# A change to a kernel

A Trainium2 kernel in raw Bass. Each change is traced through the code before it is run; then its result is given, and at the end why.

## The inputs

From the reference program:

~~~python
kernel_name = 'mk_decoder_postln_d1_seqx_r8_7f6edc'
~~~

The reference program's inputs, by name, type and shape:

~~~text
x: float32 [8, 256, 128]
ctx_1024: float32 [8, 512, 128]
L0_attn_W_DKV: float32 [128, 32]
L0_attn_W_UK: float32 [32, 128]
L0_attn_W_UV: float32 [32, 128]
L0_attn_W_UQ: float32 [128, 128]
L0_attn_W_O: float32 [128, 128]
L0_xattn_w_q: float32 [128, 128]
L0_xattn_w_k: float32 [128, 128]
L0_xattn_w_v: float32 [128, 128]
L0_xattn_w_o: float32 [128, 128]
L0_ffn_Wg: float32 [128, 8]
L0_ffn_W1: float32 [8, 128, 256]
L0_ffn_W2: float32 [8, 256, 128]
~~~

## The kernel

This version passes the check below. Parts that the changes do not touch are left out, as marked.

~~~python
from contextlib import ExitStack
import concourse.bass as bass
from concourse import mybir
F32 = mybir.dt.float32
F32R = mybir.dt.float32r
BF16 = mybir.dt.bfloat16
ALU = mybir.AluOpType
ACT = mybir.ActivationFunctionType
AX = mybir.AxisListType
P = 128
B, T, D = 8, 256, 128
TC = 512
H, HD = 16, 8
E, HID = 8, 256
QT = T // P
NT = B * QT
SCALE = float(HD) ** -0.5
LN_EPS = 1e-5
TOPW_EPS = 1e-8
BT = 4
BLOCKS = NT // BT
GATE_TILES = ((0, 12), (12, 16))
MASKED = -1e30
KV = 512
VW = 32
ROW_M = 4 * HD
class Phase:
# ... lines 28 to 32 left out
        self.G = 4 * batches_per_step
        self.S = B // batches_per_step
# ... lines 35 to 40 left out
        self.at = {"K": (0, 2), "Q": (1, 0), "V": (4, 3)} if causal else {"V": (1, 2), "K": (3, 0), "Q": (3, 2)}
# ... lines 42 to 44 left out
        self.x_before = {}
    def item(self, i, j):
        return i * self.G + (self.item0 + j)
    def units(self, i, j):
        return i * (self.G * self.UN) + (self.unit0 + j * self.UN)
# ... lines 50 to 83 left out
        for after, slot, name in ((2, 3, "ctx_T"), (3, 2, "out_proj"), (4, 3, "x_T")):
# ... lines 85 to 88 left out
    def count(self, i, main, nxt, prev):
        return sum(len(self.events(i, j, hh, main, nxt, prev)) for j in range(self.G) for hh in range(4))
    def x_start(self, i):
# ... lines 92 to 94 left out
        return i * full + (self.x_before[1] - full)
    def slots_of_step(self, i, main, nxt, prev, only=None):
        x, n = self.x_start(i), 0
        for j in range(self.G):
            for hh in range(4):
                evs = []
                for ev in self.events(i, j, hh, main, nxt, prev):
                    evs.append(ev + (x + n,))
                    n += 1
                if only is None or j == only:
                    yield j, hh, evs
def run_steps(eng, first, second, step, prepared=None):
    step(first, -1, False, first, None)
    if prepared:
        prepared()
    step(first, 0, True, first, None)
    with eng.Fori(1, first.S - 1) as i:
        step(first, i, True, first, first)
    step(first, first.S - 1, True, second, first)
    step(second, 0, True, second, first)
    with eng.Fori(1, second.S - 2) as i:
        step(second, i, True, second, second)
    step(second, second.S - 2, True, second, second)
    step(second, second.S - 1, True, None, second)
def count_events(first, second, x):
    for ph, other in ((first, None), (second, first)):
        for i in range(-1 if ph is first else 0, ph.S + (ph is second)):
# ... lines 122 to 124 left out
    return x
def run_blocks(eng, block):
    block(0, True, False)
    with eng.Fori(1, BLOCKS) as tb:
        block(tb, True, True)
    block(BLOCKS, False, True)
def wait(eng, sem, value):
    if not isinstance(value, int) or value > 0:
        eng.wait_ge(sem, value)
def decoder_layer(nc, x_tok_d, kvT_d, wdkvT_d, wuk_d, wuv_d, self_wq_d, self_wo_d,
                  cross_wq_d, cross_wk_d, cross_wv_d, cross_wo_d, wg_d, w1_d, w2_d, out_d):
    SELF = Phase(0, True, T, 2, 3, 0, 0, 0, 0, 0)
    items, units, banks = B * 4, B * 4 * SELF.UN, B * 4 * SELF.MB
    CROSS = Phase(1, False, TC, 1, 2, items, units, banks, SELF.S, B)
    XN = count_events(SELF, CROSS, 1)
    ALL_UNITS, ALL_BANKS = units + B * 4 * CROSS.UN, banks + B * 4 * CROSS.MB
    ctx = ExitStack()
    with ctx:
        def sb(name, shape, dt=F32):
            return ctx.enter_context(nc.sbuf_tensor(name, shape, dt))
        def pb(name, shape):
            return ctx.enter_context(nc.psum_tensor(name, shape, F32))
        def sem(name):
            return ctx.enter_context(nc.semaphore(name))
        x_tok = sb("x_tok", [P, NT, D])
        xT = sb("xT", [P, B * T])
        kvT = sb("kvT", [P, KV])
        w_self = sb("w_self", [P, 4, D])
        w_cross = sb("w_cross", [P, 4, D])
        w_lat = sb("w_lat", [32, 3, D])
        w_gate = sb("w_gate", [P, E])
        w1 = sb("w1", [P, E, HID])
        w1_hi = sb("w1_hi", [P, E * HID], F32R)
        w1_lo = sb("w1_lo", [P, E * HID], F32R)
        w2 = sb("w2", [P, E, 2, D])
# ... lines 160 to 164 left out
        k_stack = sb("k_stack", [P, 8192], F32R)
# ... lines 166 to 193 left out
        x_hi, x_lo = q_stack[:, 0:B * T], q_stack[:, B * T:2 * B * T]
        relu, sq = [probs[:, 0, n:n + 2048].rearrange("p (e c t) -> p e c t", e=2, c=2) for n in (0, 2048)]
        ps_s = pb("ps_s", [P, 2, 1024])
        ps_m = pb("ps_m", [P, 2, 512])
        ps_u = pb("ps_u", [P, 512])
        ps_x = pb("ps_x", [P, 512])
        k_scr = [nc.dram_tensor("k_scr_s", (SELF.S, 4, P, KV), F32).ap(),
                 nc.dram_tensor("k_scr_c", (CROSS.S, 4, P, KV), F32).ap()]
        q_scr = [nc.dram_tensor("q_scr_s", (SELF.S, 4, P, SELF.qcols), F32).ap(),
                 nc.dram_tensor("q_scr_c", (CROSS.S, 4, P, CROSS.qcols), F32).ap()]
        kv_loaded = sem("kv_loaded")
        taken = sem("taken")
        x_loaded = sem("x_loaded")
        lat_loaded = sem("lat_loaded")
        w_loaded = sem("w_loaded")
        ffn_loaded = sem("ffn_loaded")
        init_done = sem("init_done")
        q_stack_zero = sem("q_stack_zero")
        const_done = sem("const_done")
# ... lines 213 to 216 left out
        max_read = sem("max_read")
# ... lines 218 to 223 left out
        x_read = sem("x_read")
# ... lines 225 to 235 left out
        ffn_hi, ffn_lo = sem("ffn_hi"), sem("ffn_lo")
# ... lines 237 to 243 left out
        def apart(eng):
            eng.sem_inc(taken, 1)
        W = {SELF: w_self, CROSS: w_cross}
# ... lines 247 to 249 left out
        def q_view(ph, slot_item, hh, q0=0, q1=T):
            n = (4 * slot_item + hh) * T
            return q_stack[:, n + q0:n + q1]
        block = ctx.enter_context(nc.Block())
        @block.sync
        def _(sp):
            sp.dma_start(w_lat[:, 0, :], wdkvT_d).then_inc(lat_loaded, 16)
            sp.dma_start(w_lat[:, 1, :], wuk_d).then_inc(lat_loaded, 16)
            sp.dma_start(w_lat[:, 2, :], wuv_d).then_inc(lat_loaded, 16)
            sp.dma_start(kvT[:, :], kvT_d[0]).then_inc(kv_loaded, 16)
            def step(ph, i, main, nxt, prev, only=None):
                for j, hh, evs in ph.slots_of_step(i, main, nxt, prev, only):
                    for name, eph, ei, arg, x in evs:
                        if name == "max_T":
                            sp.wait_ge(x_read, x + 1)
                            c = (arg % eph.G) * 4 * T
                            sp.dma_start(q_stack[ROW_M:ROW_M + 1, c:c + 4 * T].bitcast(F32),
                                         mx_row[:, arg % 2, :].bitcast(F32)).then_inc(mx_loaded[arg % 2], 16)
                        if name in ("K", "Q"):
                            sp.wait_ge(x_read, x + 1)
                            apart(sp)
                            scr = (k_scr if name == "K" else q_scr)[eph.n][ei + arg]
                            parts, cols = (k_parts, KV) if name == "K" else (q_parts, eph.qcols)
                            order = "(rep hl) p k -> rep p hl k" if name == "K" else "(hl rep) p k -> rep p hl k"
                            dst = scr.rearrange(order, rep=2)
                            for rep in range(2):
                                sp.dma_start(dst[rep], parts[:, :, 0:cols].bitcast(F32))\
                                  .then_inc(k_spilled if name == "K" else q_spilled, 16)
                        if name == "V" and not (eph is CROSS and isinstance(ei, int) and ei + arg == CROSS.S - 1):
                            sp.wait_ge(x_full, x + 1)
                            apart(sp)
                            sp.dma_start(kvT[:, :], kvT_d[ei + (arg + eph.step0 + 1)]).then_inc(kv_loaded, 16)
                    if nxt and (j, hh) in ph.load_at:
                        slot = ph.load_at.index((j, hh))
                        nph, ni = (ph, i + 1) if nxt is ph else (nxt, 0)
                        if main:
                            sp.wait_ge(qk_done, ph.units(i, (slot + 1) * (ph.G // ph.slots)))
                            apart(sp)
                        elif slot == 0:
                            sp.wait_ge(const_done, 1)
                            sp.wait_ge(q_stack_zero, 1)
                        if slot == 0:
                            sp.wait_ge(k_spilled, (i + (2 + ph.step0)) * 32)
                            sp.wait_ge(q_spilled, (i + (2 + ph.step0)) * 32)
                            apart(sp)
                        for scr, stack, width in ((k_scr, k_stack, nph.keys), (q_scr, q_stack, T)):
                            if nph is SELF:
                                bb, h0 = slot // 2, (slot % 2) * 8
                                cols = 8 * width
                                src = scr[0][ni].rearrange("r (d h) k -> (r d) h k", d=HD)\
                                    [:, h0:h0 + 8, bb * width:(bb + 1) * width]
                            else:
                                cols = 4 * width
                                src = scr[1][ni, :, 32 * slot:32 * slot + 32, :]\
                                    .rearrange("r (d h) k -> r d (h k)", d=HD)
                            sp.dma_start(stack[0:4 * HD, slot * cols:(slot + 1) * cols].bitcast(F32), src)\
                              .then_inc(stack_loaded[nph.n][slot], 16)
            run_steps(sp, SELF, CROSS, step)
            out_v = out_d.rearrange("(b t p) d -> b p t d", t=4, p=P)
            with sp.Fori(0, 4) as tb:
                sp.wait_ge(fin_done, tb * 4 + 4)
                apart(sp)
                sp.dma_start(out_v[tb], res[:, :, :]).then_inc(stored, 16)
            sp.wait_ge(stored, 16 * 4)
        @block.gpsimd
        def _(pool):
            pool.memset(ident[:, :], 0.0).then_inc(init_done, 1)
            pool.memset(ident_b[:, :], 0.0).then_inc(init_done, 1)
            pool.memset(mask_b[:, :], 0.0).then_inc(init_done, 1)
            pool.memset(k_stack[:, :].bitcast(F32), 0.0).then_inc(init_done, 1)
            pool.memset(v_aug[:, :, :, :].rearrange("p a b c -> p (a b c)"), 0.0).then_inc(init_done, 1)
            pool.wait_ge(init_done, 5)
            for m in (ident, ident_b):
                pool.affine_select(out=m[:, :], in_=m[:, :], compare_op=ALU.not_equal, fill=1.0, base=0,
                                   pattern=[[-1, P]], channel_multiplier=1).then_inc(init_done, 1)
            pool.affine_select(out=mask_b[:, :], in_=mask_b[:, :], compare_op=ALU.is_ge, fill=MASKED, base=0,
                               pattern=[[-1, P]], channel_multiplier=1).then_inc(init_done, 1)
            pool.memset(v_aug[:, :, :, HD:HD + 1].rearrange("p a b c -> p (a b c)"), 1.0).then_inc(init_done, 1)
            pool.memset(gp[:, :, E:2 * E], -1.0).then_inc(init_done, 1)
            pool.memset(minus_half[:, :], -0.5).then_inc(init_done, 1)
            pool.wait_ge(init_done, 11)
            pool.memset(k_stack[ROW_M:ROW_M + 1, :].bitcast(F32), -1.0).then_inc(init_done, 1)
            pool.wait_ge(init_done, 12)
            pool.memset(top[:, :, :], -1.0).then_inc(const_done, 1)
            def inv_std(tiles, chain, base):
                apart(pool)
                pool.tensor_scalar(rstd[:, 0:tiles], mv[:, 0:tiles, 1], LN_EPS, 1.0, ALU.add, ALU.mult)\
                    .then_inc(chain, 1)
                pool.wait_ge(chain, base + 1)
                pool.tensor_tensor(rstd[:, 0:tiles], rstd[:, 0:tiles], minus_half[:, 0:tiles], ALU.pow)\
                    .then_inc(chain, 1)
                pool.wait_ge(chain, base + 2)
                apart(pool)
            def step(ph, i, main, nxt, prev, only=None):
                for j in range(ph.G) if only is None else (only,):
                    w = ph.item(i, j)
                    if j == 0 and main:
                        pool.wait_ge(x_read, ph.x_start(i))
                        wait(pool, pv_done, w)
                        apart(pool)
                        pool.tensor_scalar(v_aug[:, :, :, 0:HD],
                                           v_new[:, :, :].rearrange("p c (h d) -> p c h d", d=HD),
                                           1.0, 0.0, ALU.mult, ALU.add).then_inc(v_spread, 1)
                        pool.wait_ge(v_spread, i + (ph.step0 + 1))
                    if main and ph.causal:
                        pool.wait_ge(exp_done, ph.units(i, j + 1))
                        apart(pool)
                        pr = probs[:, j % 2, 0:2048].rearrange("p (b q) -> p b q", q=256)[:, :, 0:P]
                        pool.affine_select(out=pr, in_=pr, compare_op=ALU.is_ge, fill=0.0, base=0,
                                           pattern=[[0, 8], [1, P]], channel_multiplier=-1)\
                            .then_inc(masked, 1)
                    last = ph.earlier(i, j, 3, main, prev)
                    if last and last[2] % 4 == 3:
                        bph, bi, bj = last
                        bn = bi * bph.bps + (bph.batch0 + bj // 4)
                        pool.wait_ge(mv_ready, bn + 1)
                        inv_std(QT, rstd_chain, bn * 2)
                    if main:
                        pool.wait_ge(qk_done, ph.units(i, j + 1))
                        apart(pool)
                        if ph.causal:
                            pool.wait_ge(masked, w + 1)
                            apart(pool)
                        c = j * 4 * T
                        pool.memset(q_stack[ROW_M:ROW_M + 1, c:c + 4 * T].bitcast(F32), 0.0).then_inc(q_row_zero, 1)
                        pool.wait_ge(q_row_zero, w + 1)
            run_steps(pool, SELF, CROSS, step)
            def block_(tb, main, prev):
                for e in range(E if main else 2):
                    if main:
                        pool.wait_ge(relu_done, tb * (2 * E) + (2 * e + 1))
                        wait(pool, y_done, tb * E + (e - 1))
                        pool.tensor_tensor(sq[:, e % 2, 0, :], relu[:, e % 2, 0, :], relu[:, e % 2, 0, :],
                                           ALU.mult).then_inc(sq_done[0], 1)
                    if e == 1 and prev:
                        pool.wait_ge(fin_mv, tb * BT)
                        inv_std(BT, fin_rstd, tb * 2 - 2)
                    if isinstance(tb, int) and main and e < CROSS.G:
                        step(CROSS, CROSS.S, False, None, CROSS, e)
            run_blocks(pool, block_)
        @block.scalar
        def _(act):
            def copy(out, in_):
                return nc.scalar.activation(out, in_, ACT.Copy)
            act.dma_start(w_self[:, 0, :], self_wq_d).then_inc(w_loaded, 16)
            act.dma_start(w_self[:, 3, :], self_wo_d).then_inc(w_loaded, 16)
            act.dma_start(x_tok[:, :, :], x_tok_d.rearrange("(t p) d -> p t d", p=P)).then_inc(x_loaded, 16)
            for n, d in enumerate((cross_wq_d, cross_wk_d, cross_wv_d, cross_wo_d)):
                act.dma_start(w_cross[:, n, :], d).then_inc(w_loaded, 16)
            act.dma_start(w_gate[:, :], wg_d).then_inc(ffn_loaded, 16)
            act.dma_start(w1[:, :, :], w1_d).then_inc(ffn_loaded, 16)
            act.dma_start(w2[:, :, :, :], w2_d).then_inc(ffn_loaded, 16)
            act.wait_ge(x_full, 1)
            copy(w_self[:, 1:3, :].rearrange("p a b -> p (a b)"), ps_x[:, 0:2 * D]).then_inc(x_read, 1)
            def step(ph, i, main, nxt, prev, only=None):
                for j, hh, evs in ph.slots_of_step(i, main, nxt, prev, only):
                    w = ph.item(i, j)
                    if main and hh % ph.UH == 0:
                        u = hh // ph.UH
                        act.wait_ge(qk_done, ph.units(i, j) + (u + 1))
                        if hh == 0:
                            wait(act, pv_done, w - 1)
                        if ph.causal:
                            nc.scalar.activation(
                                probs[:, j % 2, u * 1024:u * 1024 + 1024]
                                .rearrange("p (h c) -> p h c", h=2)[:, :, 0:384],
                                ps_s[:, u % 2, :].rearrange("p (h c) -> p h c", h=2)[:, :, 0:384],
                                ACT.Exp, scale=SCALE).then_inc(exp_done, 1)
                        else:
                            nc.scalar.activation(probs[:, j % 2, hh * 1024:hh * 1024 + 1024], ps_s[:, u % 2, :],
                                                 ACT.Exp, scale=SCALE).then_inc(exp_done, 1)
                    if hh == 3 and ph.earlier(i, j, 1, main, prev):
                        act.wait_ge(pv_done, w)
                        wait(act, u_turned, w - 1)
                        copy(u_sb[:, :], ps_u[:, 0:T]).then_inc(u_read, 1)
                    for name, eph, ei, arg, x in evs:
                        if name in ("max_T", "K", "Q", "V", "ctx_T", "x_T"):
                            act.wait_ge(x_full, x + 1)
                        if name == "max_T":
                            copy(mx_row[:, arg % 2, :], ps_x[0:4, 0:T]).then_inc(x_read, 1)
                        if name == "K":
                            wait(act, k_spilled, ei * 32 + 32 * (arg + eph.step0))
                            copy(k_parts[:, 0, :], ps_x[:, 0:KV]).then_inc(k_hi, 1)
                        if name == "Q":
                            wait(act, q_spilled, ei * 32 + 32 * (arg + eph.step0))
                            copy(q_parts[:, 0, 0:eph.qcols], ps_x[:, 0:eph.qcols]).then_inc(q_hi, 1)
                        if name == "V":
                            wait(act, v_spread, ei + (arg + eph.step0))
                            copy(v_new[:, :, :].rearrange("p c n -> p (c n)"), ps_x[:, 0:KV]).then_inc(x_read, 1)
                        if name == "ctx_T":
                            copy(ctxT[:, :], ps_x[:, 0:T]).then_inc(x_read, 1)
                        if name == "x_T":
                            b = ei * eph.bps + arg // 4
                            copy(x_tok[:, bass.ds(b * QT, QT), :], xn[:, :, :])
                            copy(xT[:, bass.ds(b * T, T)], ps_x[:, 0:T]).then_inc(x_read, 1)
            def split_w1():
                act.wait_ge(ffn_loaded, 48)
                copy(w1_hi[:, :], w1[:, :, :].rearrange("p e n -> p (e n)")).then_inc(ffn_hi, 1)
            run_steps(act, SELF, CROSS, step, split_w1)
            act.wait_ge(qk_done, ALL_UNITS)
            act.wait_ge(max_done, ALL_BANKS)
            act.wait_ge(q_row_zero, 2 * items)
            copy(x_hi[:, 0:512], xT[:, 0:512]).then_inc(ffn_hi, 1)
            def gate_exp(part):
                t0, t1 = GATE_TILES[part]
                act.wait_ge(lt_sub, part + 1)
                nc.scalar.activation(lexp[:, t0:t1, :], lsub[:, t0:t1, :], ACT.Exp).then_inc(lt_exp, 1)
            def block_(tb, main, prev):
                for e in range(E if main else 0):
                    for c in range(2):
                        act.wait_ge(h_done, tb * (2 * E) + (2 * e + c + 1))
                        wait(act, sq_done[c], tb * E + (e - 1))
                        nc.scalar.activation(relu[:, e % 2, c, :], ps_s[:, e % 2, 512 * c:512 * c + 512],
                                             ACT.Relu).then_inc(relu_done, 1)
                    if isinstance(tb, int) and e in (0, 5):
                        gate_exp(e // 5)
                    if isinstance(tb, int) and main and e < CROSS.G:
                        step(CROSS, CROSS.S, False, None, CROSS, e)
                    if isinstance(tb, int) and e == 4:
                        act.wait_ge(x_read, XN)
                        copy(x_hi[:, 512:2048], xT[:, 512:2048]).then_inc(ffn_hi, 1)
            run_blocks(act, block_)
        @block.vector
        def _(dve):
            v = nc.vector
            v.memset(q_stack[:, :].bitcast(F32), 0.0).then_inc(q_stack_zero, 1)
            dve.wait_ge(x_loaded, 16)
            def moments(y, tiles, chain, base, done):
                for t in range(tiles):
                    v.bn_stats(stats[:, t, :], y[:, t, :]).then_inc(chain, 1)
                dve.wait_ge(chain, base + tiles)
                apart(dve)
                for t in range(tiles):
                    done(t, v.bn_aggr(mv[:, t, :], stats[:, t, :]))
            def normalise(y, out, tiles, done):
                apart(dve)
                for t in range(tiles):
                    v.tensor_scalar(out[:, t, :], y[:, t, :], mv[:, t, 0:1], rstd[:, t:t + 1],
                                    ALU.subtract, ALU.mult).then_inc(done, 1)
# ... lines 489 to 494 left out
                o = ctxn[:, :, 32 * g:32 * g + 32].rearrange("p t (h c) -> p t h c", c=HD)
                v.tensor_tensor(o, u[:, :, :, 0:HD], rden[:, :, :, None].broadcast_to([P, QT, 4, HD]),
                                ALU.mult).then_inc(u_divided, 1)
            def step(ph, i, main, nxt, prev, only=None):
                for j, hh, evs in ph.slots_of_step(i, main, nxt, prev, only):
                    w = ph.item(i, j)
                    t_item = ph.later(i, j, 0, main, nxt)
                    if t_item:
                        tph, ti, tj = t_item
                        if tph.causal:
                            dve.wait_ge(max_done, tph.banks(ti, tj) + (hh + 1))
                            v.tensor_reduce(out=mx[:, tj % 2, 0, hh:hh + 1], in_=ps_m[:, hh % 2, 0:P],
                                            axis=AX.X, op=ALU.max)
                            v.tensor_reduce(out=mx[:, tj % 2, 1, hh:hh + 1], in_=ps_m[:, hh % 2, P:3 * P],
                                            axis=AX.X, op=ALU.max).then_inc(max_read, 1)
                        else:
                            dve.wait_ge(max_done, tph.banks(ti, tj) + (2 * hh + 1))
                            v.tensor_reduce(out=mx[:, tj % 2, 0, hh:hh + 1], in_=ps_m[:, 0, :],
                                            axis=AX.X, op=ALU.max).then_inc(max_read, 1)
                    two_ago = ph.earlier(i, j, 2, main, prev)
                    if hh == 0 and two_ago:
                        divide(w, two_ago)
                    if t_item and not tph.causal:
                        dve.wait_ge(max_done, tph.banks(ti, tj) + (2 * hh + 2))
                        v.tensor_reduce(out=mx[:, tj % 2, 1, hh:hh + 1], in_=ps_m[:, 1, :],
                                        axis=AX.X, op=ALU.max).then_inc(max_read, 1)
                    last = ph.earlier(i, j, 4, main, prev)
                    if hh == 2 and last and last[2] % 4 == 3:
                        bph, bi, bj = last
                        dve.wait_ge(rstd_chain, bi * (2 * bph.bps) + 2 * (bph.batch0 + bj // 4 + 1))
                        normalise(y_sb, xn, QT, x_new)
                    for name, eph, ei, arg, x in evs:
                        if name in ("K", "Q"):
                            dve.wait_ge(k_hi if name == "K" else q_hi, ei + (arg + eph.step0 + 1))
                            parts, cols = (k_parts, KV) if name == "K" else (q_parts, eph.qcols)
                            v.tensor_tensor(parts[:, 1, 0:cols], ps_x[:, 0:cols],
                                            parts[:, 0, 0:cols].bitcast(F32), ALU.subtract).then_inc(x_read, 1)
                        if name == "out_proj":
                            dve.wait_ge(x_full, x + 1)
                            b = ei * eph.bps + arg // 4
                            bn = ei * eph.bps + (eph.batch0 + arg // 4)
                            wait(dve, x_new, bn * QT)
                            v.tensor_tensor(y_sb[:, 0:QT, :],
                                            ps_x[:, 0:T].rearrange("p (t d) -> p t d", t=QT),
                                            x_tok[:, bass.ds(b * QT, QT), :], ALU.add).then_inc(x_read, 1)
                            dve.wait_ge(x_read, x + 1)
                            def done(t, ins):
                                if t == QT - 1:
                                    ins.then_inc(mv_ready, 1)
                            moments(y_sb, QT, ln_chain, bn * QT, done)
            def split_w1():
                dve.wait_ge(ffn_hi, 1)
                v.tensor_tensor(w1_lo[:, :], w1[:, :, :].rearrange("p e n -> p (e n)"),
                                w1_hi[:, :].bitcast(F32), ALU.subtract).then_inc(ffn_lo, 1)
            run_steps(dve, SELF, CROSS, step, split_w1)
            dve.wait_ge(ffn_hi, 2)
            v.tensor_tensor(x_lo[:, 0:512], xT[:, 0:512], x_hi[:, 0:512].bitcast(F32),
                            ALU.subtract).then_inc(ffn_lo, 1)
            def gate(part, count):
                t0, t1 = GATE_TILES[part]
                n = t1 - t0
                def link(ins, more=0):
                    nonlocal count
                    count += 1 + more
                    ins.then_inc(gate_chain, 1)
                    dve.wait_ge(gate_chain, count)
                    apart(dve)
                dve.wait_ge(lt_done, part + 1)
                lt = (ps_m[:, 0, 0:n * E] if part == 0 else ps_u[:, 0:n * E]).rearrange("p (t e) -> p t e", e=E)
                link(v.tensor_reduce(out=lmax[:, t0:t1], in_=lt, axis=AX.X, op=ALU.max))
                v.tensor_tensor(lsub[:, t0:t1, :], lt, lmax[:, t0:t1, None].broadcast_to([P, n, E]),
                                ALU.subtract).then_inc(lt_sub, 1)
                dve.wait_ge(lt_exp, part + 1)
                link(v.tensor_reduce(out=lsum[:, t0:t1], in_=lexp[:, t0:t1, :], axis=AX.X, op=ALU.add))
                link(v.reciprocal(lrec[:, t0:t1], lsum[:, t0:t1]))
                link(v.tensor_tensor(gp[:, t0:t1, 0:E], lexp[:, t0:t1, :],
                                     lrec[:, t0:t1, None].broadcast_to([P, n, E]), ALU.mult))
                for t in range(t0, t1 - 1):
                    v.max(out=rest[:, t, 0:E], in_=gp[:, t, 0:E]).then_inc(gate_chain, 1)
                link(v.max(out=rest[:, t1 - 1, 0:E], in_=gp[:, t1 - 1, 0:E]), n - 1)
                link(v.tensor_copy(top[:, t0:t1, 0:2], rest[:, t0:t1, 0:2]))
                link(v.scalar_tensor_tensor(lsum[:, t0:t1], top[:, t0:t1, 0], TOPW_EPS, top[:, t0:t1, 1],
                                            op0=ALU.add, op1=ALU.add))
                v.reciprocal(lrec[:, t0:t1], lsum[:, t0:t1]).then_inc(gate_chain, 1)
                for t in range(t0, t1 - 1):
                    v.match_replace(out=rest[:, t, :], in_to_replace=top[:, t, :], in_values=gp[:, t, :],
                                    imm_value=0.0).then_inc(gate_chain, 1)
                link(v.match_replace(out=rest[:, t1 - 1, :], in_to_replace=top[:, t1 - 1, :],
                                     in_values=gp[:, t1 - 1, :], imm_value=0.0), n)
                link(v.tensor_tensor(comb[:, t0:t1, :], gp[:, t0:t1, 0:E], rest[:, t0:t1, 0:E], ALU.subtract))
                v.tensor_tensor(comb[:, t0:t1, :], comb[:, t0:t1, :],
                                lrec[:, t0:t1, None].broadcast_to([P, n, E]), ALU.mult).then_inc(comb_ready, 1)
                return count
            def block_(tb, main, prev):
                for e in range(E if main else 2):
# ... lines 590 to 614 left out
                            v.scalar_tensor_tensor(acc[:, a, t, :], ps_m[:, a, t * D:(t + 1) * D],
                                                   comb_b[:, t, ex:ex + 1], src, op0=ALU.mult, op1=ALU.add)\
                                .then_inc(acc_chain, 1)
                    if isinstance(tb, int) and main and e == 4:
                        dve.wait_ge(ffn_hi, 3)
                        v.tensor_tensor(x_lo[:, 512:2048], xT[:, 512:2048], x_hi[:, 512:2048].bitcast(F32),
                                        ALU.subtract).then_inc(ffn_lo, 1)
                        gate(1, links)
                    if e == 1 and prev:
                        dve.wait_ge(acc_chain, tb * (BT * E))
                        def done(t, ins):
                            ins.then_inc(fin_mv, 1)
                        moments(acc[:, 1], BT, fin_chain, tb * BT - BT, done)
                    if prev and e == (2 if main else 1):
                        dve.wait_ge(fin_rstd, tb * 2)
                        wait(dve, stored, tb * 16 - 16)
                        normalise(acc[:, 1], res, BT, fin_done)
                    if isinstance(tb, int) and main and e < CROSS.G:
                        step(CROSS, CROSS.S, False, None, CROSS, e)
            links = gate(0, 0)
            run_blocks(dve, block_)
        @block.tensor
        def _(pe):
            mm = nc.tensor.matmul
            pe.wait_ge(lat_loaded, 48)
            for n in range(2):
                last = mm(ps_x[:, n * D:(n + 1) * D], w_lat[:, 0, :], w_lat[:, 1 + n, :], start=True, stop=True)
            last.then_inc(x_full, 1)
            pe.wait_ge(const_done, 1)
            def step(ph, i, main, nxt, prev, only=None):
                for j, hh, evs in ph.slots_of_step(i, main, nxt, prev, only):
                    w = ph.item(i, j)
# ... lines 647 to 660 left out
                    if t_item:
                        tph, ti, tj = t_item
                        local = tj % tph.G
                        if hh == 0:
                            pe.wait_ge(stack_loaded[tph.n][local // (tph.G // tph.slots)],
                                       ti * 32 + 32 * (tj // tph.G + 1))
                            before = SELF.G if isinstance(ti, int) and ti + tj // tph.G == 0 else tph.G
                            wait(pe, q_row_zero, tph.item(ti, tj) + (1 - before))
                        kv = k_view(tph, local, hh)
                        if tph.causal:
                            wait(pe, max_read, tph.banks(ti, tj) + (hh - 1))
                            m = ps_m[:, hh % 2, 0:512].rearrange("p (b q) -> p b q", q=256)[:, :, 0:P]
                            mm(ps_m[:, hh % 2, 0:P], q_view(tph, local, hh, 0, P), kv[:, 0:P],
# ... lines 674 to 713 left out
                    for name, eph, ei, arg, x in evs:
                        wait(pe, x_read, x)
                        if name == "max_T":
                            pe.wait_ge(max_read, eph.banks(ei, arg + 1))
                            for t in range(QT):
                                last = nc.tensor.transpose(ps_x[0:4, t * P:(t + 1) * P], mx[:, arg % 2, t, :],
                                                           ident[:, :])
                        if name == "K":
                            pe.wait_ge(kv_loaded, ei * 16 + 16 * (arg + eph.step0 + 1))
                            last = mm(ps_x[:, 0:KV], W[eph][:, 1, :], kvT[:, :], start=True, stop=True)
                        if name == "Q":
                            if eph is SELF:
                                if isinstance(ei, int) and ei < 0:
                                    pe.wait_ge(w_loaded, 16 * 6)
                                src = kvT[:, :]
                            elif isinstance(ei, int):
                                src = xT[:, (ei + arg) * T:(ei + arg + 1) * T]
# ... lines 731 to 750 left out
            run_steps(pe, SELF, CROSS, step)
            def logits(part, out):
                t0, t1 = GATE_TILES[part]
                for t in range(t0, t1):
                    last = mm(out[:, (t - t0) * E:(t - t0 + 1) * E], xT[:, t * P:(t + 1) * P], w_gate[:, :],
                              start=True, stop=True)
                last.then_inc(lt_done, 1)
            pe.wait_ge(ffn_loaded, 48)
            pe.wait_ge(x_read, CROSS.x_before[CROSS.S])
            pe.wait_ge(max_read, ALL_BANKS)
            logits(0, ps_m[:, 0, :])
            pe.wait_ge(exp_done, ALL_UNITS)
            def block_(tb, main, prev):
                for e in range(E if main else 2):
                    if main:
                        for c in range(2):
                            if isinstance(tb, int):
                                toks_hi, toks_lo = (x[:, tb * 512:tb * 512 + 512] for x in (x_hi, x_lo))
                                if (tb, e, c) == (0, 0, 0):
                                    pe.wait_ge(ffn_lo, 2)
                            else:
                                toks_hi, toks_lo = (x[:, bass.ds(tb * 512, 512)] for x in (x_hi, x_lo))
# ... lines 773 to 788 left out
                                last = mm(ps_m[:, a, t * D:(t + 1) * D], sq[:, a, c, t * P:(t + 1) * P],
                                          w2[:, ex, c, :], start=(c == 0), stop=(c == 1))
                        last.then_inc(y_done, 1)
                    if isinstance(tb, int) and main and e < CROSS.G:
                        step(CROSS, CROSS.S, False, None, CROSS, e)
                    if isinstance(tb, int) and main and e == CROSS.G:
                        pe.wait_ge(x_read, XN)
                        pe.wait_ge(u_divided, 2 * items)
                        logits(1, ps_u[:, :])
                    if isinstance(tb, int) and main and e == E - 1:
                        pe.wait_ge(ffn_lo, 3)
            run_blocks(pe, block_)
def kernel(x, ctx_1024, L0_attn_W_DKV, L0_attn_W_UK, L0_attn_W_UV, L0_attn_W_UQ, L0_attn_W_O,
           L0_xattn_w_q, L0_xattn_w_k, L0_xattn_w_v, L0_xattn_w_o, L0_ffn_Wg, L0_ffn_W1, L0_ffn_W2):
    import numpy as np
    import concourse.bacc as bacc
    from concourse.bass_utils import run_bass_kernel_spmd
    a = {n: np.asarray(v) for n, v in locals().items() if n[0] in "xcL"}
    x, ctx_kv = a["x"], a["ctx_1024"]
    by_dim = np.arange(D).reshape(H, HD).T.reshape(-1)
    by_group = np.arange(D).reshape(4, 4, HD).transpose(0, 2, 1).reshape(-1)
    kvT = np.concatenate([x.reshape(B // 2, KV, D).transpose(0, 2, 1), ctx_kv.transpose(0, 2, 1)])
    arrays = {
        "x_tok": x.reshape(B * T, D),
        "kvT": kvT,
        "wdkvT": a["L0_attn_W_DKV"].T,
        "wuk": a["L0_attn_W_UK"][:, by_dim],
        "wuv": a["L0_attn_W_UV"],
        "self_wq": a["L0_attn_W_UQ"][:, by_dim],
        "self_wo": a["L0_attn_W_O"],
        "cross_wq": a["L0_xattn_w_q"].T[:, by_group],
        "cross_wk": a["L0_xattn_w_k"].T[:, by_group],
        "cross_wv": a["L0_xattn_w_v"].T,
        "cross_wo": a["L0_xattn_w_o"].T,
        "wg": a["L0_ffn_Wg"],
        "w1": a["L0_ffn_W1"].transpose(1, 0, 2),
        "w2": a["L0_ffn_W2"].reshape(E, 2, P, D).transpose(2, 0, 1, 3),
    }
    arrays = {f"{n}_dram": np.ascontiguousarray(v) for n, v in arrays.items()}
    nc = bacc.Bacc("TRN2", target_bir_lowering=False, num_devices=1)
    args = [nc.dram_tensor(n, v.shape, mybir.dt.from_np(v.dtype), kind="ExternalInput").ap()
            for n, v in arrays.items()]
    out = nc.dram_tensor("out_dram", (B * T, D), F32, kind="ExternalOutput").ap()
    decoder_layer(nc, *args, out)
    r = run_bass_kernel_spmd(nc, [arrays], core_ids=[0])
    return r.results[0]["out_dram"].reshape(B, T, D)
~~~

## The check

Each version is built for the chip and then run in the instruction-level simulator with its race detector on. The run must end, and the outputs must be finite and agree with the reference within bounds. A version can fail by a data race, a semaphore race, a deadlock, NaN or inf, wrong values, a read of memory that it has not written, or a refusal by the build. The simulator fills memory that was never written with NaN and refuses most reads of bytes that still belong to an earlier tile.

## Change 1, to the kernel above

~~~diff
--- before.py
+++ after.py
@@ -19,6 +19,7 @@
 TOPW_EPS = 1e-8
 BT = 4
 BLOCKS = NT // BT
+REST_AT = (0, 1, 3, 5)
 GATE_TILES = ((0, 12), (12, 16))
 MASKED = -1e30
 KV = 512
@@ -103,10 +104,8 @@
                     n += 1
                 if only is None or j == only:
                     yield j, hh, evs
-def run_steps(eng, first, second, step, prepared=None):
+def run_steps(eng, first, second, step):
     step(first, -1, False, first, None)
-    if prepared:
-        prepared()
     step(first, 0, True, first, None)
     with eng.Fori(1, first.S - 1) as i:
         step(first, i, True, first, first)
@@ -131,8 +130,7 @@
 def wait(eng, sem, value):
     if not isinstance(value, int) or value > 0:
         eng.wait_ge(sem, value)
-def decoder_layer(nc, x_tok_d, kvT_d, wdkvT_d, wuk_d, wuv_d, self_wq_d, self_wo_d,
-                  cross_wq_d, cross_wk_d, cross_wv_d, cross_wo_d, wg_d, w1_d, w2_d, out_d):
+def decoder_layer(nc, x_tok_d, kvT_d, w_lat_d, w_self_d, w_cross_d, wg_d, w1_d, w2_d, out_d):
     SELF = Phase(0, True, T, 2, 3, 0, 0, 0, 0, 0)
     items, units, banks = B * 4, B * 4 * SELF.UN, B * 4 * SELF.MB
     CROSS = Phase(1, False, TC, 1, 2, items, units, banks, SELF.S, B)
@@ -205,7 +203,7 @@
         taken = sem("taken")
         x_loaded = sem("x_loaded")
         lat_loaded = sem("lat_loaded")
-        w_loaded = sem("w_loaded")
+        w_loaded, cross_loaded = sem("w_loaded"), sem("cross_loaded")
         ffn_loaded = sem("ffn_loaded")
         init_done = sem("init_done")
         q_stack_zero = sem("q_stack_zero")
@@ -253,10 +251,13 @@
         block = ctx.enter_context(nc.Block())
         @block.sync
         def _(sp):
-            sp.dma_start(w_lat[:, 0, :], wdkvT_d).then_inc(lat_loaded, 16)
-            sp.dma_start(w_lat[:, 1, :], wuk_d).then_inc(lat_loaded, 16)
-            sp.dma_start(w_lat[:, 2, :], wuv_d).then_inc(lat_loaded, 16)
+            sp.dma_start(w_lat[:, :, :], w_lat_d).then_inc(lat_loaded, 16)
             sp.dma_start(kvT[:, :], kvT_d[0]).then_inc(kv_loaded, 16)
+            sp.dma_start(w1[:, :, :], w1_d).then_inc(ffn_loaded, 16)
+            sp.dma_start(x_tok[:, :, :], x_tok_d.rearrange("(t p) d -> p t d", p=P)).then_inc(x_loaded, 16)
+            sp.dma_start(w_cross[:, :, :], w_cross_d).then_inc(cross_loaded, 16)
+            sp.dma_start(w_gate[:, :], wg_d).then_inc(ffn_loaded, 16)
+            sp.dma_start(w2[:, :, :, :], w2_d).then_inc(ffn_loaded, 16)
             def step(ph, i, main, nxt, prev, only=None):
                 for j, hh, evs in ph.slots_of_step(i, main, nxt, prev, only):
                     for name, eph, ei, arg, x in evs:
@@ -316,7 +317,7 @@
             pool.memset(ident[:, :], 0.0).then_inc(init_done, 1)
             pool.memset(ident_b[:, :], 0.0).then_inc(init_done, 1)
             pool.memset(mask_b[:, :], 0.0).then_inc(init_done, 1)
-            pool.memset(k_stack[:, :].bitcast(F32), 0.0).then_inc(init_done, 1)
+            pool.memset(k_stack[:, :].bitcast(F32), -1.0).then_inc(init_done, 1)
             pool.memset(v_aug[:, :, :, :].rearrange("p a b c -> p (a b c)"), 0.0).then_inc(init_done, 1)
             pool.wait_ge(init_done, 5)
             for m in (ident, ident_b):
@@ -328,8 +329,6 @@
             pool.memset(gp[:, :, E:2 * E], -1.0).then_inc(init_done, 1)
             pool.memset(minus_half[:, :], -0.5).then_inc(init_done, 1)
             pool.wait_ge(init_done, 11)
-            pool.memset(k_stack[ROW_M:ROW_M + 1, :].bitcast(F32), -1.0).then_inc(init_done, 1)
-            pool.wait_ge(init_done, 12)
             pool.memset(top[:, :, :], -1.0).then_inc(const_done, 1)
             def inv_std(tiles, chain, base):
                 apart(pool)
@@ -384,23 +383,19 @@
                     if e == 1 and prev:
                         pool.wait_ge(fin_mv, tb * BT)
                         inv_std(BT, fin_rstd, tb * 2 - 2)
-                    if isinstance(tb, int) and main and e < CROSS.G:
-                        step(CROSS, CROSS.S, False, None, CROSS, e)
+                    if isinstance(tb, int) and main and e in REST_AT:
+                        step(CROSS, CROSS.S, False, None, CROSS, REST_AT.index(e))
             run_blocks(pool, block_)
         @block.scalar
         def _(act):
             def copy(out, in_):
                 return nc.scalar.activation(out, in_, ACT.Copy)
-            act.dma_start(w_self[:, 0, :], self_wq_d).then_inc(w_loaded, 16)
-            act.dma_start(w_self[:, 3, :], self_wo_d).then_inc(w_loaded, 16)
-            act.dma_start(x_tok[:, :, :], x_tok_d.rearrange("(t p) d -> p t d", p=P)).then_inc(x_loaded, 16)
-            for n, d in enumerate((cross_wq_d, cross_wk_d, cross_wv_d, cross_wo_d)):
-                act.dma_start(w_cross[:, n, :], d).then_inc(w_loaded, 16)
-            act.dma_start(w_gate[:, :], wg_d).then_inc(ffn_loaded, 16)
-            act.dma_start(w1[:, :, :], w1_d).then_inc(ffn_loaded, 16)
-            act.dma_start(w2[:, :, :, :], w2_d).then_inc(ffn_loaded, 16)
+            act.dma_start(w_self[:, 0::3, :], w_self_d).then_inc(w_loaded, 16)
             act.wait_ge(x_full, 1)
             copy(w_self[:, 1:3, :].rearrange("p a b -> p (a b)"), ps_x[:, 0:2 * D]).then_inc(x_read, 1)
+            def split_w1():
+                act.wait_ge(ffn_loaded, 48)
+                copy(w1_hi[:, :], w1[:, :, :].rearrange("p e n -> p (e n)")).then_inc(ffn_hi, 1)
             def step(ph, i, main, nxt, prev, only=None):
                 for j, hh, evs in ph.slots_of_step(i, main, nxt, prev, only):
                     w = ph.item(i, j)
@@ -442,10 +437,9 @@
                             b = ei * eph.bps + arg // 4
                             copy(x_tok[:, bass.ds(b * QT, QT), :], xn[:, :, :])
                             copy(xT[:, bass.ds(b * T, T)], ps_x[:, 0:T]).then_inc(x_read, 1)
-            def split_w1():
-                act.wait_ge(ffn_loaded, 48)
-                copy(w1_hi[:, :], w1[:, :, :].rearrange("p e n -> p (e n)")).then_inc(ffn_hi, 1)
-            run_steps(act, SELF, CROSS, step, split_w1)
+                    if isinstance(i, int) and i < 0 and (j, hh) == ph.at["V"]:
+                        split_w1()
+            run_steps(act, SELF, CROSS, step)
             act.wait_ge(qk_done, ALL_UNITS)
             act.wait_ge(max_done, ALL_BANKS)
             act.wait_ge(q_row_zero, 2 * items)
@@ -461,19 +455,20 @@
                         wait(act, sq_done[c], tb * E + (e - 1))
                         nc.scalar.activation(relu[:, e % 2, c, :], ps_s[:, e % 2, 512 * c:512 * c + 512],
                                              ACT.Relu).then_inc(relu_done, 1)
-                    if isinstance(tb, int) and e in (0, 5):
-                        gate_exp(e // 5)
-                    if isinstance(tb, int) and main and e < CROSS.G:
-                        step(CROSS, CROSS.S, False, None, CROSS, e)
-                    if isinstance(tb, int) and e == 4:
-                        act.wait_ge(x_read, XN)
-                        copy(x_hi[:, 512:2048], xT[:, 512:2048]).then_inc(ffn_hi, 1)
+                    if isinstance(tb, int) and main and e in REST_AT:
+                        step(CROSS, CROSS.S, False, None, CROSS, REST_AT.index(e))
+                    if isinstance(tb, int) and e in (2, 6):
+                        c0, c1 = (512, 1536) if e == 2 else (1536, 2048)
+                        if e == 6:
+                            act.wait_ge(x_read, XN)
+                        copy(x_hi[:, c0:c1], xT[:, c0:c1]).then_inc(ffn_hi, 1)
+                    if isinstance(tb, int) and e in (1, 6):
+                        gate_exp(e // 6)
             run_blocks(act, block_)
         @block.vector
         def _(dve):
             v = nc.vector
             v.memset(q_stack[:, :].bitcast(F32), 0.0).then_inc(q_stack_zero, 1)
-            dve.wait_ge(x_loaded, 16)
             def moments(y, tiles, chain, base, done):
                 for t in range(tiles):
                     v.bn_stats(stats[:, t, :], y[:, t, :]).then_inc(chain, 1)
@@ -495,6 +490,10 @@
                 o = ctxn[:, :, 32 * g:32 * g + 32].rearrange("p t (h c) -> p t h c", c=HD)
                 v.tensor_tensor(o, u[:, :, :, 0:HD], rden[:, :, :, None].broadcast_to([P, QT, 4, HD]),
                                 ALU.mult).then_inc(u_divided, 1)
+            def split_w1():
+                dve.wait_ge(ffn_hi, 1)
+                v.tensor_tensor(w1_lo[:, :], w1[:, :, :].rearrange("p e n -> p (e n)"),
+                                w1_hi[:, :].bitcast(F32), ALU.subtract).then_inc(ffn_lo, 1)
             def step(ph, i, main, nxt, prev, only=None):
                 for j, hh, evs in ph.slots_of_step(i, main, nxt, prev, only):
                     w = ph.item(i, j)
@@ -532,6 +531,8 @@
                         if name == "out_proj":
                             dve.wait_ge(x_full, x + 1)
                             b = ei * eph.bps + arg // 4
+                            if eph is SELF and isinstance(ei, int) and ei == 0:
+                                dve.wait_ge(x_loaded, 16)
                             bn = ei * eph.bps + (eph.batch0 + arg // 4)
                             wait(dve, x_new, bn * QT)
                             v.tensor_tensor(y_sb[:, 0:QT, :],
@@ -542,11 +543,9 @@
                                 if t == QT - 1:
                                     ins.then_inc(mv_ready, 1)
                             moments(y_sb, QT, ln_chain, bn * QT, done)
-            def split_w1():
-                dve.wait_ge(ffn_hi, 1)
-                v.tensor_tensor(w1_lo[:, :], w1[:, :, :].rearrange("p e n -> p (e n)"),
-                                w1_hi[:, :].bitcast(F32), ALU.subtract).then_inc(ffn_lo, 1)
-            run_steps(dve, SELF, CROSS, step, split_w1)
+                    if isinstance(i, int) and i < 0 and (j, hh) == ph.at["V"]:
+                        split_w1()
+            run_steps(dve, SELF, CROSS, step)
             dve.wait_ge(ffn_hi, 2)
             v.tensor_tensor(x_lo[:, 0:512], xT[:, 0:512], x_hi[:, 0:512].bitcast(F32),
                             ALU.subtract).then_inc(ffn_lo, 1)
@@ -615,11 +614,6 @@
                             v.scalar_tensor_tensor(acc[:, a, t, :], ps_m[:, a, t * D:(t + 1) * D],
                                                    comb_b[:, t, ex:ex + 1], src, op0=ALU.mult, op1=ALU.add)\
                                 .then_inc(acc_chain, 1)
-                    if isinstance(tb, int) and main and e == 4:
-                        dve.wait_ge(ffn_hi, 3)
-                        v.tensor_tensor(x_lo[:, 512:2048], xT[:, 512:2048], x_hi[:, 512:2048].bitcast(F32),
-                                        ALU.subtract).then_inc(ffn_lo, 1)
-                        gate(1, links)
                     if e == 1 and prev:
                         dve.wait_ge(acc_chain, tb * (BT * E))
                         def done(t, ins):
@@ -629,18 +623,25 @@
                         dve.wait_ge(fin_rstd, tb * 2)
                         wait(dve, stored, tb * 16 - 16)
                         normalise(acc[:, 1], res, BT, fin_done)
-                    if isinstance(tb, int) and main and e < CROSS.G:
-                        step(CROSS, CROSS.S, False, None, CROSS, e)
-            links = gate(0, 0)
+                    if isinstance(tb, int) and main and e in REST_AT:
+                        step(CROSS, CROSS.S, False, None, CROSS, REST_AT.index(e))
+                    if isinstance(tb, int) and main and e == 1:
+                        links = gate(0, 0)
+                    if isinstance(tb, int) and main and e in (2, 6):
+                        c0, c1 = (512, 1536) if e == 2 else (1536, 2048)
+                        dve.wait_ge(ffn_hi, 3 if e == 2 else 4)
+                        v.tensor_tensor(x_lo[:, c0:c1], xT[:, c0:c1], x_hi[:, c0:c1].bitcast(F32),
+                                        ALU.subtract).then_inc(ffn_lo, 1)
+                    if isinstance(tb, int) and main and e == 6:
+                        gate(1, links)
             run_blocks(dve, block_)
         @block.tensor
         def _(pe):
             mm = nc.tensor.matmul
-            pe.wait_ge(lat_loaded, 48)
+            pe.wait_ge(lat_loaded, 16)
             for n in range(2):
                 last = mm(ps_x[:, n * D:(n + 1) * D], w_lat[:, 0, :], w_lat[:, 1 + n, :], start=True, stop=True)
             last.then_inc(x_full, 1)
-            pe.wait_ge(const_done, 1)
             def step(ph, i, main, nxt, prev, only=None):
                 for j, hh, evs in ph.slots_of_step(i, main, nxt, prev, only):
                     w = ph.item(i, j)
@@ -661,6 +662,8 @@
                     if t_item:
                         tph, ti, tj = t_item
                         local = tj % tph.G
+                        if isinstance(i, int) and i < 0 and hh == 0:
+                            pe.wait_ge(const_done, 1)
                         if hh == 0:
                             pe.wait_ge(stack_loaded[tph.n][local // (tph.G // tph.slots)],
                                        ti * 32 + 32 * (tj // tph.G + 1))
@@ -719,12 +722,14 @@
                                 last = nc.tensor.transpose(ps_x[0:4, t * P:(t + 1) * P], mx[:, arg % 2, t, :],
                                                            ident[:, :])
                         if name == "K":
+                            if eph is CROSS and isinstance(ei, int) and ei + arg == 0:
+                                pe.wait_ge(cross_loaded, 16)
                             pe.wait_ge(kv_loaded, ei * 16 + 16 * (arg + eph.step0 + 1))
                             last = mm(ps_x[:, 0:KV], W[eph][:, 1, :], kvT[:, :], start=True, stop=True)
                         if name == "Q":
                             if eph is SELF:
                                 if isinstance(ei, int) and ei < 0:
-                                    pe.wait_ge(w_loaded, 16 * 6)
+                                    pe.wait_ge(w_loaded, 16)
                                 src = kvT[:, :]
                             elif isinstance(ei, int):
                                 src = xT[:, (ei + arg) * T:(ei + arg + 1) * T]
@@ -756,9 +761,6 @@
                               start=True, stop=True)
                 last.then_inc(lt_done, 1)
             pe.wait_ge(ffn_loaded, 48)
-            pe.wait_ge(x_read, CROSS.x_before[CROSS.S])
-            pe.wait_ge(max_read, ALL_BANKS)
-            logits(0, ps_m[:, 0, :])
             pe.wait_ge(exp_done, ALL_UNITS)
             def block_(tb, main, prev):
                 for e in range(E if main else 2):
@@ -789,14 +791,18 @@
                                 last = mm(ps_m[:, a, t * D:(t + 1) * D], sq[:, a, c, t * P:(t + 1) * P],
                                           w2[:, ex, c, :], start=(c == 0), stop=(c == 1))
                         last.then_inc(y_done, 1)
-                    if isinstance(tb, int) and main and e < CROSS.G:
-                        step(CROSS, CROSS.S, False, None, CROSS, e)
-                    if isinstance(tb, int) and main and e == CROSS.G:
+                    if isinstance(tb, int) and main and e in REST_AT:
+                        step(CROSS, CROSS.S, False, None, CROSS, REST_AT.index(e))
+                    if isinstance(tb, int) and main and e == 0:
+                        pe.wait_ge(x_read, CROSS.x_before[CROSS.S])
+                        pe.wait_ge(max_read, ALL_BANKS)
+                        logits(0, ps_m[:, 0, :])
+                    if isinstance(tb, int) and main and e == 6:
                         pe.wait_ge(x_read, XN)
                         pe.wait_ge(u_divided, 2 * items)
                         logits(1, ps_u[:, :])
                     if isinstance(tb, int) and main and e == E - 1:
-                        pe.wait_ge(ffn_lo, 3)
+                        pe.wait_ge(ffn_lo, 4)
             run_blocks(pe, block_)
 def kernel(x, ctx_1024, L0_attn_W_DKV, L0_attn_W_UK, L0_attn_W_UV, L0_attn_W_UQ, L0_attn_W_O,
            L0_xattn_w_q, L0_xattn_w_k, L0_xattn_w_v, L0_xattn_w_o, L0_ffn_Wg, L0_ffn_W1, L0_ffn_W2):
@@ -811,15 +817,10 @@
     arrays = {
         "x_tok": x.reshape(B * T, D),
         "kvT": kvT,
-        "wdkvT": a["L0_attn_W_DKV"].T,
-        "wuk": a["L0_attn_W_UK"][:, by_dim],
-        "wuv": a["L0_attn_W_UV"],
-        "self_wq": a["L0_attn_W_UQ"][:, by_dim],
-        "self_wo": a["L0_attn_W_O"],
-        "cross_wq": a["L0_xattn_w_q"].T[:, by_group],
-        "cross_wk": a["L0_xattn_w_k"].T[:, by_group],
-        "cross_wv": a["L0_xattn_w_v"].T,
-        "cross_wo": a["L0_xattn_w_o"].T,
+        "w_lat": np.stack([a["L0_attn_W_DKV"].T, a["L0_attn_W_UK"][:, by_dim], a["L0_attn_W_UV"]], axis=1),
+        "w_self": np.stack([a["L0_attn_W_UQ"][:, by_dim], a["L0_attn_W_O"]], axis=1),
+        "w_cross": np.stack([a["L0_xattn_w_q"].T[:, by_group], a["L0_xattn_w_k"].T[:, by_group],
+                             a["L0_xattn_w_v"].T, a["L0_xattn_w_o"].T], axis=1),
         "wg": a["L0_ffn_Wg"],
         "w1": a["L0_ffn_W1"].transpose(1, 0, 2),
         "w2": a["L0_ffn_W2"].reshape(E, 2, P, D).transpose(2, 0, 1, 3),
~~~

### Trace

1. The hunks in order.
- `REST_AT = (0, 1, 3, 5)` sets the FFN slots for the four tail items of CROSS.
- `run_steps` loses `prepared`; `decoder_layer` takes packed weights.
- `cross_loaded` is a new semaphore. The SP queue now loads `w_lat` (one DMA), `w1`, `x_tok`, `w_cross`, `w_gate` and `w2`.
- Pool fills all of `k_stack` with -1.0 and drops the row memset and the wait for 12.
- ACT loads `w_self[:, 0::3, :]`. `split_w1` runs inside step -1 on ACT and DVE.
- `x_hi` and `x_lo` are made in three pieces; `gate_exp` moves to e 1 and 6.
- DVE waits for `x_loaded` at the first out_proj; `gate(0, 0)` moves to e == 1 and `gate(1, links)` to e == 6.
- PE: `lat_loaded` 16, `const_done` later, `cross_loaded`, `w_loaded` 16, `logits(0, ps_m[:, 0, :])` at the end of e == 0, `logits(1)` at e == 6, `ffn_lo` 4.
- The host stacks the weights.

2. Host shapes. `w_lat` stacks three [32,128] arrays on axis 1 into [32,3,128], the tile's shape. `w_self` becomes [128,2,128]; `0::3` over 4 picks rows 0 and 3, also [128,2,128]. `w_cross` is [128,4,128]. Dictionary order x_tok, kvT, w_lat, w_self, w_cross, wg, w1, w2 matches the signature. The ACT copy writes `w_self[:, 1:3, :]`, which is disjoint from rows 0 and 3.

3. Load counts. `lat_loaded` gets one DMA: 16. `w_loaded` gets one: 16. `ffn_loaded` gets w1, w_gate and w2: 48, and both waiters ask for the full 48, so completion order among the three does not matter. The Trainium skill's DMA page says only the full increment means landed, and every new wait uses a full sum.

4. Is `w_cross` read before `cross_loaded`? The wait sits in the "K" event of CROSS with `ei + arg == 0`. V of the same step reads the same `kvT`, and SP reloads `kvT` after V, so that K must precede V. Q is later than K in both printed `at` tables, (0,2) before (1,0) and (3,0) before (3,2). The transition step, `first.S - 1 = 3`, makes CROSS's first K, with `ei` and `arg` 0, so the test can be true. `events` is left out; the printed tables and the reload fix the order.

5. `k_stack` rows. `q_stack` is zeroed whole, and the loads fill rows 0..31 and `ROW_M` = 32. Rows 33..127 hold -1.0 against 0.0, which gives 0. Init counts: five memsets, three selects, three memsets make 11, so `init_done` 11 is reached. SP still waits for `const_done` before it writes the stack.

6. `const_done` on PE. In step -1 the wait comes at `t_item` with hh == 0, ahead of the first score matmul there. `max_T` transposes with `ident` come after such a max item. K, Q and V use no constants, so the constants are covered.

7. `split_w1` in step -1. SELF has G = 8, so slot (4,3) is visited once. ACT waits for `ffn_loaded` 48, which SP issued before any wait; DVE waits for `ffn_hi` 1. ACT needs nothing later from DVE to get there, so no cycle forms. On `x_tok`, the first out_proj is item 3 plus three, in step 0 with `ei` = 0, and it waits for `x_loaded`. Later ones follow on the same queue.

8. The `x_hi` pieces. At e == 2 ACT copies xT columns 512..1535, batches 2..5. Tail item 3 belongs to batch 7, whose x_T is four items later, in tail slot 3. Batch 5 finished two steps earlier, and later `x_full` waits on ACT follow PE's waits on `x_read`, so the read is ordered. Batch 7's x_T runs at e == 5; the copy of 1536..2047 at e == 6 waits for `XN`. `ffn_hi` goes 1, 2, 3, 4 and `ffn_lo` likewise. PE waits for 2 first and 4 at e == 7, before tb = 1.

9. Deadlock around the gate. PE issues `logits(0)` at e == 0. DVE at e == 1 waits for `lt_done` 1, then `lt_exp` 1. ACT reaches `gate_exp(0)` at e == 1 after relu 1, which needs `h_done` from PE, and PE does not need the gate for it. At e == 6 the chain is x_T at 5, `XN`, logits, `lt_sub` 2, `lt_exp` 2. It closes. `links` is set at e == 1 and used at e == 6 of the same call.

10. Who reuses `ps_m[:, 0, :]` after `logits(0)`? The y matmuls write `ps_m[:, a, t * D:(t + 1) * D]` from `sq[:, a, c, ...]`. The lag is two: the last block runs `range(2)`, and pool waits for `y_done` of `tb * E + (e - 1)` before overwriting `sq[e % 2]`. So expert 0's y has a = 0 and is issued at e == 2, into columns 0..511 of the bank whose columns 0..95 hold the logits of tiles 0..11.

11. What held that write back before? `sq_done[1]` can only be DVE's, since pool increments `sq_done[0]` alone and ACT neither. DVE ran `links = gate(0, 0)` before `run_blocks`, so its first `sq_done[1]` implied the logits had been read. Expert 0's y consumes that sq, and was ordered behind the gate.

12. Now DVE's order is: e = 0 sq, tail item 0; e = 1 sq, tail item 1, then `gate(0, 0)`. The square of expert 0 is finished before the gate reads `lt = ps_m[:, 0, 0:96]`. Other links from the gate to PE by e == 2:
- `relu_done` for h of e = 2 needs relu 0, before ACT's `gate_exp(0)`.
- The ctx_T in tail item 1 needs DVE's divide, which precedes the gate.
- Pool's sq 0 needs only relu 0.
- `acc_chain` for bank 0's first use has nothing to count.
None waits for `lt_sub`, and the printed PE lines contain no wait on it. PE lines 773 to 788 are left out; an existing `lt_sub` wait there would close this, but none is shown and the diff adds none.

13. The effect: the DVE reductions and subtraction of bank 0 and PE's y write to bank 0 are unordered. The skill's PSUM page says a TensorE write against a VectorE access in one bank × quadrant collides, and the order must come from a semaphore.

14. `comb_b` is filled in left-out DVE lines. The old block's `comb_b` is needed up to e == 1, so a fill from e == 2 would follow the gate. `logits(1)` goes to `ps_u` after `u_divided` 2 * items, with no later user of that bank in print.

15. Weighing. Loads, counts and deadlock checks hold. The fault met first is the lost order between `gate(0, 0)` reading `ps_m` bank 0 and expert 0's y write at e == 2. It rests on the printed waits, with some doubt from the unseen PE lines. The forecast is a data race on `ps_m`.

Verdict before the run: it fails with a data race (chance of passing: 42 in 100).

### Result

The version passed the check.

## Why change 1 passed

A near version deadlocked:

~~~text
DeadlockException: Deadlock detected!
simulate(): machine quiescent with 9 timeline(s) still parked — deadlock:
  Core 0: DVE waits for ACT, ACT waits for DVE.
  The program has branches, so an instruction said to be still to come may never run.
  Core 0: DVE is stuck at I-3338 (TensorTensor, kernel.py:633): ffn_hi (Sem147) is 3 and must be >= 4. ACT I-2002 (Activation, kernel.py:392) would add 1, but comes 1 instruction after I-2000, where ACT is stuck.
  Core 0: ACT is stuck at I-2000 (Activation, kernel.py:450): lt_sub (Sem143) is 1 and must be >= 2. DVE I-3343 (TensorTensor, kernel.py:564) would add 1, but comes 3 instructions after I-3338, where DVE is stuck.
[cut]
~~~

From that version to this one:

~~~diff
--- before.py
+++ after.py
@@ -458,6 +458,4 @@
                     if isinstance(tb, int) and main and e in REST_AT:
                         step(CROSS, CROSS.S, False, None, CROSS, REST_AT.index(e))
-                    if isinstance(tb, int) and e in (1, 6):
-                        gate_exp(e // 6)
                     if isinstance(tb, int) and e in (2, 6):
                         c0, c1 = (512, 1536) if e == 2 else (1536, 2048)
@@ -465,4 +463,6 @@
                             act.wait_ge(x_read, XN)
                         copy(x_hi[:, c0:c1], xT[:, c0:c1]).then_inc(ffn_hi, 1)
+                    if isinstance(tb, int) and e in (1, 6):
+                        gate_exp(e // 6)
             run_blocks(act, block_)
         @block.vector
~~~

The tightest place is e == 6 of block 0. DVE first runs `dve.wait_ge(ffn_hi, 3 if e == 2 else 4)` and only then `gate(1, links)`, whose subtraction raises `lt_sub` to 2. ACT's `gate_exp(1)` waits for that value. ACT must therefore issue the `x_hi` copy that raises `ffn_hi` to 4 before `gate_exp(e // 6)`. The passing code does so: `copy(x_hi[:, c0:c1], xT[:, c0:c1]).then_inc(ffn_hi, 1)` stands above `if isinstance(tb, int) and e in (1, 6):`.

The near version has the two blocks swapped. Its message shows DVE at I-3338 with `ffn_hi` 3 of 4 and ACT at I-2000 with `lt_sub` 1 of 2. I-2002 and I-3343, which would release them, each stand behind the other wait. The rule comes from the code and the message: an engine's own later instruction cannot release its present wait. At e == 1 the order is harmless, because DVE runs `links = gate(0, 0)` before its e == 2 wait for `ffn_hi` 3.

The bank 0 reuse also came out clean in the simulator. No printed wait orders the gate's read before expert 0's y write, so that order likely stands in the left-out lines; which line gives it is not shown.

On a chip. No chip run of this version is shown, and a pass in the simulator leaves that open.

The trace in hindsight. Step 12 went wrong. It granted that PE lines were left out, yet "None waits for `lt_sub`" was carried into step 15 as the deciding fault. The printed PE lines show no `lt_sub` wait, but they do not show the full set of waits ahead of the y matmuls either. They supported an open question there, not a finding, and the run reported no race.

Step 9 closed too early. Its chain "x_T at 5, `XN`, logits, `lt_sub` 2, `lt_exp` 2" omits DVE's wait for `ffn_hi` 4, which stands before `gate(1, links)`. Step 8 had counted `ffn_hi` to 4 but did not set it against `lt_sub`. Reading ACT's and DVE's e == 6 lines side by side would have shown that copy before `gate_exp` is what makes it end. "It closes" was right, but without that reason.

The load counts in step 3 and the e == 1 order in step 9 stand.

To carry over. When a change moves blocks that two engines run in the same loop slot, list each engine's waits and increments there in issue order, and check that every increment precedes any wait that depends, through the other engine, on it. A missing order argued across left-out lines stays an open question.
